# A change to a kernel

A Trainium2 kernel in raw Bass. Each change is traced through the code before it is run; then its result is given, and at the end why.

## The inputs

From the reference program:

~~~python
kernel_name = 'mk_seq_preln_d1_jaxref_r4_2e23f5'
_drawn_inputs = setup_inputs
def setup_inputs(seed: int=0):
    np.random.seed(seed)
    _w = jnp.asarray
    def _L0_attn_setup():
        import jax, jax.numpy as jnp
        import numpy as np
        B, T, D_MODEL, D_STATE = (8, 512, 256, 64)
        key = jax.random.key(seed)
        ks = jax.random.split(key, 10)
        def lecun(k, shape):
            fan_in = shape[0]
            return jax.random.normal(k, shape, dtype=jnp.float32) / jnp.sqrt(jnp.float32(fan_in))
        return {'x': jax.random.normal(ks[0], (B, T, D_MODEL), dtype=jnp.float32), 'W_in': lecun(ks[1], (D_MODEL, D_STATE)), 'b_in': jnp.zeros((D_STATE,), dtype=jnp.float32), 'W_gate': lecun(ks[2], (D_MODEL, D_MODEL)), 'b_gate': jnp.zeros((D_MODEL,), dtype=jnp.float32), 'W_out': lecun(ks[3], (D_MODEL, D_MODEL)), 'b_out': jnp.zeros((D_MODEL,), dtype=jnp.float32), 'A': lecun(ks[4], (D_STATE, D_STATE)) * 0.1, 'Bm': lecun(ks[5], (D_STATE, D_STATE)), 'C': lecun(ks[6], (D_MODEL, D_STATE)), 'D': lecun(ks[7], (D_MODEL, D_STATE))}
    _L0_attn_in = _L0_attn_setup()
    def _L0_ffn_setup():
        import jax, jax.numpy as jnp
        import numpy as np
        B, T, D, E = (4, 256, 256, 8)
        HD = 4 * D
        key = jax.random.key(seed)
        k1, k2, k3, k4 = jax.random.split(key, 4)
        std = 0.5 * D ** (-0.5)
        bound = 3.0 ** 0.5 * std
        x = jax.random.normal(k1, (B, T, D), dtype=jnp.float32)
        router_w = jax.random.normal(k2, (E, D), dtype=jnp.float32) * 0.02
        expert_fc = jax.random.uniform(k3, (E, D, HD), dtype=jnp.float32, minval=-bound, maxval=bound)
        expert_proj = jax.random.normal(k4, (E, D, HD), dtype=jnp.float32) * 0.02
        return {'x': x, 'router_w': router_w, 'expert_fc': expert_fc, 'expert_proj': expert_proj}
    _L0_ffn_in = _L0_ffn_setup()
    _d = {'L0_attn_x': _L0_attn_in['x'], 'L0_attn_W_in': _L0_attn_in['W_in'], 'L0_attn_b_in': _L0_attn_in['b_in'], 'L0_attn_W_gate': _L0_attn_in['W_gate'], 'L0_attn_b_gate': _L0_attn_in['b_gate'], 'L0_attn_W_out': _L0_attn_in['W_out'], 'L0_attn_b_out': _L0_attn_in['b_out'], 'L0_attn_A': _L0_attn_in['A'], 'L0_attn_Bm': _L0_attn_in['Bm'], 'L0_attn_C': _L0_attn_in['C'], 'L0_attn_D': _L0_attn_in['D'], 'L0_ffn_router_w': _L0_ffn_in['router_w'], 'L0_ffn_expert_fc': _L0_ffn_in['expert_fc'], 'L0_ffn_expert_proj': _L0_ffn_in['expert_proj']}
    _x0 = _d['L0_attn_x']
    _d['L0_attn_x'] = jax.random.normal(jax.random.fold_in(jax.random.key(seed), 1), (2, 2048, 256), dtype=_x0.dtype)
    del _x0
    return _d
def setup_inputs(seed=0):
    import zlib
    import numpy as np
    out = dict(_drawn_inputs(seed))
    spreads = {'L0_attn_b_in': (0.0, 0.1), 'L0_attn_b_gate': (0.0, 0.324), 'L0_attn_b_out': (0.0, 0.1)}
    factors = {}
    for name, (base, spread) in spreads.items():
        noise = np.random.default_rng([zlib.crc32(name.encode()), seed]).standard_normal(out[name].shape)
        drawn = base * np.exp(spread * noise) if base else spread * noise
        out[name] = jnp.asarray(drawn.astype(out[name].dtype))
    for name, factor in factors.items():
        out[name] = (out[name] * factor).astype(out[name].dtype)
    return out
~~~

## The kernel

This version passes the check below. Parts that the changes do not touch are left out, as marked.

~~~python
from contextlib import ExitStack
import concourse.bass as bass
from concourse import mybir
ALU = mybir.AluOpType
ACT = mybir.ActivationFunctionType
F32 = mybir.dt.float32
F32R = mybir.dt.float32r
I32 = mybir.dt.int32
# ... lines 9 to 19 stand in the diff
    NJ = P
    L = T // NJ
# ... lines 22 to 28 stand in the diff
    WC = KC * HD + HC * D
    EPS = 1e-5
# ... lines 31 to 34 left out
    with ExitStack() as ctx:
        def sem(name):
            return ctx.enter_context(nc.semaphore(name))
        def allocator(stack):
            def sb(name, shape, dt=F32):
                return stack.enter_context(nc.sbuf_tensor(name, shape, dt))
            return sb
        sb = allocator(ctx)
        rows = sb("rows", [P, NB, L, ROW])
# ... lines 44 to 47 left out
        ident = sb("ident", [P, P])
        ones = sb("ones", [P, P])
        tri = sb("tri", [P, P])
        eps_s = sb("eps_s", [P, 1])
# ... lines 52 to 54 left out
        prob = sb("prob", [P, NR, NE])
        pick = sb("pick", [P, NR, NE])
        onehot = sb("onehot", [P, NR, NE])
        count = [sb(f"count{n}", [P, NR, NE]) for n in range(2)]
# ... lines 59 to 64 stand in the diff
        base = sb("base", [P, NE])
        bounds = sb("bounds", [P, NE + 1], I32)
# ... lines 67 to 74 left out
        fetched = sb("fetched", [P, 2, ROW])
# ... lines 76 to 82 left out
        xe = gate_cols[:, 14 * TT:16 * TT].rearrange("p (h d) -> p h d", h=2)
        slot_v = gate_cols[:, 0:NR * NSLOT].rearrange("p (r s) -> p r s", r=NR)
        mixer = ExitStack()
        sb = allocator(mixer)
        hu = sb("hu", [P, L, BC])
# ... lines 88 to 117 stand in the diff
        var_sum = sb("var_sum", [P, L, NB])
        neg_mean = sb("neg_mean", [P, L, NB])
        var = sb("var", [P, L, NB])
        std = sb("std", [P, L, NB])
        rstd = sb("rstd", [P, L, NB])
# ... lines 123 to 128 left out
        sb = allocator(ctx)
        hid_h = sb("hid_h", [P, HC, TT], F32R)
        hid_l = sb("hid_l", [P, HC, TT], F32R)
        wh1 = sb("wh1", [P, WC], F32R)
        wl1 = sb("wl1", [P, WC], F32R)
# ... lines 134 to 143 stand in the diff
        s_const = sem("s_const")
        s_split = sem("s_split")
        s_pmm = sem("s_pmm")
# ... lines 147 to 152 stand in the diff
        s_xn = sem("s_xn")
        s_xt = sem("s_xt")
# ... lines 155 to 157 left out
        s_us = sem("s_us")
        s_g = sem("s_g")
        s_gs = sem("s_gs")
        s_e = sem("s_e")
# ... lines 162 to 171 left out
        s_x1 = sem("s_x1")
        s_bn = sem("s_bn")
        s_mv = sem("s_mv")
# ... lines 175 to 184 stand in the diff
        s_cnt = sem("s_cnt")
        s_hot = sem("s_hot")
# ... lines 187 to 204 left out
        s_res = sem("s_res")
        s_out = sem("s_out")
# ... lines 207 to 214 stand in the diff
                engine.wait_ge(s, value)
            engine.sem_inc(s_tick, 1)
        @block.sync
# ... lines 218 to 242 stand in the diff
            for q in range(4):
                sp.wait_ge(s_nm, (q + 1) * QI)
                sp.wait_ge(s_rc, (q + 1) * QI)
                sp.dma_start(scratch_rows[:, :, q * QI:(q + 1) * QI, :],
                             rows[:, :, q * QI:(q + 1) * QI, :]).then_inc(s_st, 16)
            with sp.Fori(0, NE - 1) as e:
                sp.wait_ge(s_wsd, e + 1)
# ... lines 250 to 255 left out
        def _(pool):
# ... lines 257 to 262 left out
            pool.wait_ge(s_const, 3)
            pool.tensor_copy(powers[:, L, :], ident[0:S, 0:S]).then_inc(s_const, 1)
            pool.memset(eps_s[:], EPS).then_inc(s_const, 1)
            pool.affine_select(out=tri[:], in_=ones[:], compare_op=ALU.is_gt, fill=0.0, base=0,
                               pattern=[[1, P]], channel_multiplier=-1).then_inc(s_const, 1)
            pool.iota(prefer[:], pattern=[[-1, NE]], base=NE, channel_multiplier=0,
                      allow_small_or_imprecise_dtypes=True).then_inc(s_const, 1)
            pool.iota(lane[:], pattern=[[1, P]], base=0, channel_multiplier=0,
# ... lines 271 to 282 stand in the diff
                    c = slice(n * HALF, (n + 1) * HALF)
                    pool.tensor_scalar(wh[par][:, c], wraw[:, c], 1.0, 0.0, ALU.mult, ALU.add).then_inc(s_wsh, 1)
            def low_weights(par, nth):
                pool.wait_ge(s_wsh, (nth + 1) * 2)
                c = slice(HALF, WC)
                pool.tensor_tensor(wl[par][:, c], wraw[:, c], wh[par][:, c].bitcast(F32),
                                   ALU.subtract).then_inc(s_wsp, 1)
            with pool.Fori(0, L) as i:
                pool.wait_ge(s_xn, i + 1)
                for b in range(NB):
# ... lines 293 to 298 stand in the diff
            pool.wait_ge(s_st, 16 * 4)
            pool.wait_ge(s_out, 32)
            def fetch(t):
                pool.tensor_copy(id_in[:], ids[:, bass.ds(t * 2, 2)]).then_inc(s_idc, 1)
# ... lines 303 to 348 left out
        def _(act):
            def copies(n, pairs):
                act.wait_ge(s_pmm, n)
                for dst, src in pairs:
                    last = act.copy(dst, src)
                last.then_inc(s_pcp, 1)
            for n, m in enumerate((1, 2, 4, 8)):
                new = bank[5][0:S, 0:m * S]
                pairs = [(powers[:, L - 2 * m:L - m, :].rearrange("p k s -> p (k s)"), new),
                         (pow_t[:, n, :], bank[2][0:S, 0:S])]
# ... lines 359 to 377 stand in the diff
                    act.wait_ge(s_g, i - 1)
                act.copy(xt_h[:, par, :, :].rearrange("p k c -> p (k c)"), bank[par][:, :]).then_inc(s_xth, 1)
            def block_a(i, par, free, more=True):
# ... lines 381 to 405 stand in the diff
                    act.copy(hu[0:S, bass.ds(i + 1, 1), 0:NJ].rearrange("p o c -> p (o c)"),
                             bank[2][0:S, 0:NJ]).then_inc(s_hs0, 1)
                if upto == 4 * L or 1 <= upto < L + 1:
                    act.wait_ge(s_mv, i)
                    if upto >= 3:
# ... lines 411 to 430 stand in the diff
                act.copy(xe_h[:].rearrange("p k c -> p (k c)"), bank[4][:, :]).then_inc(s_xeh, 1)
# ... lines 432 to 452 left out
        def _(pe):
            def three_pass(dst, lhs, rhs, start, stop):
                pe.matmul(dst, lhs[1], rhs[0], start=start, stop=False)
                pe.matmul(dst, lhs[0], rhs[1], start=False, stop=False)
                return pe.matmul(dst, lhs[0], rhs[0], start=False, stop=stop)
# ... lines 458 to 465 stand in the diff
                one(bank[5][0:S, 0:m * S], tr, powers[:, L - m:L, :].rearrange("p k s -> p (k s)"))
                one(bank[2][0:S, 0:S], powers[:, L - m, :], tr).then_inc(s_pmm, 1)
# ... lines 468 to 490 stand in the diff
                        last = pe.transpose(bank[par][:, k * BC + b * NJ:k * BC + (b + 1) * NJ],
                                            src[:, par, b, k * P:(k + 1) * P], ident[:])
                last.then_inc(done, 1)
            def turn_a(i, par, free):
                pe.wait_ge(s_xn, i + 1)
                if free:
                    pe.wait_ge(s_xtl, i - 1)
                turn(xn, par, s_xt)
            def block_a(i, par, nth):
                pe.wait_ge(s_xtl, i + 1)
# ... lines 501 to 508 stand in the diff
                for m in range(KC):
                    for k in range(KC):
                        w = (w_gate_h[:, k, m * P:(m + 1) * P], w_gate_l[:, k, m * P:(m + 1) * P])
                        last = three_pass(bank[3 + par][:, m * BC:(m + 1) * BC], w, xs(k), k == 0, k == KC - 1)
# ... lines 513 to 538 stand in the diff
            for r in range(4):
# ... lines 540 to 547 left out
            def block_b(i, par, upto=4 * L):
                live = lambda lo, hi: upto == 4 * L or lo <= upto < hi
# ... lines 550 to 569 left out
                if live(1, L + 1):
                    pe.wait_ge(s_yg, i)
                    if upto >= 2:
# ... lines 573 to 601 stand in the diff
            one(bank[0][:, 0:NE], tri[:], total)
            one(bank[1][:, 0:NE], ones[:], total).then_inc(s_cnt, 1)
            for r in range(NR):
                if r % (NR // 2) == 0:
                    pe.wait_ge(s_hot, 1 + r // (NR // 2))
# ... lines 607 to 619 left out
            with pe.Fori(0, NE // 2) as q:
                for par in range(2):
# ... lines 622 to 625 left out
                    with pe.Fori(first, end) as t:
# ... lines 627 to 651 left out
                            last = project(c)
# ... lines 653 to 682 stand in the diff
                for b in range(NB):
                    last = dve.tensor_scalar(xn[:, par, b, :],
                                             rows[:, b, bass.ds(i, 1), 0:D].rearrange("p o d -> p (o d)"),
                                             neg_mean[:, bass.ds(i, 1), b], rstd[:, bass.ds(i, 1), b],
                                             ALU.add, ALU.mult)
                last.then_inc(s_xn, 1)
            def low1(i, par):
                dve.wait_ge(s_xth, i + 1)
# ... lines 691 to 709 stand in the diff
            dve.tensor_copy(sums_t[:], bank67[:, :, 0:S]).then_inc(s_ecp, 1)
            for b in range(NB):
                dve.wait_ge(s_cmm, b + 1)
                dve.tensor_copy(carry[:, 0, b, :], bank[b][0:S, 0:NJ]).then_inc(s_ccp, 1)
# ... lines 714 to 736 left out
            def block_b(i, par, upto=4 * L):
                live = lambda lo, hi: upto == 4 * L or lo <= upto < hi
                if live(0, L - 1):
                    dve.wait_ge(s_h, i + 1)
                    dve.tensor_copy(hu[0:S, bass.ds(i + 1, 1), NJ:BC].rearrange("p o c -> p (o c)"),
                                    bank67[0:S, 1, 0:NJ]).then_inc(s_hs1, 1)
                if live(0, L):
# ... lines 744 to 746 left out
                    dve.tensor_tensor(yg[:, par, :, :], bank[3 + par][:, :].rearrange("p (m c) -> p m c", m=KC),
                                      gate[:, :, bass.ds(i, 1), :].rearrange("p m o c -> p m (o c)"),
# ... lines 749 to 770 stand in the diff
                                            rows[:, b, bass.ds(i - 1, 1), 0:D].rearrange("p o d -> p (o d)"))
                    last.then_inc(s_bn, 1)
                    wait_apart(dve, (s_bn, i))
                    for b in range(NB):
# ... lines 775 to 787 stand in the diff
                block_b(i, i % 2, i)
            chain = [0]
            def link(ins):
                chain[0] += 1
                ins.then_inc(s_rt, 1)
                dve.wait_ge(s_rt, chain[0])
            def over_e(v):
# ... lines 795 to 803 stand in the diff
            link(dve.tensor_reduce(rsum[:], prob[:], AX_X, ALU.add))
# ... lines 805 to 851 left out
            dve.tensor_scalar(ids[:], bank[2][:, 0:NSLOT], float(NTOK), None, ALU.add).then_inc(s_ids, 1)
            def prepare(t):
                dve.wait_ge(s_in, t * 32 + 32)
# ... lines 855 to 862 stand in the diff
                dve.tensor_tensor(xe_l[:].rearrange("p k c -> p (k c)"), bank[4][:, :],
                                  xe_h[:].rearrange("p k c -> p (k c)").bitcast(F32), ALU.subtract).then_inc(s_xel, 1)
# ... lines 865 to 910 left out
def kernel(**inputs):
# ... lines 912 to 915 left out
    g = {k: _np.asarray(v) for k, v in inputs.items()}
# ... lines 917 to 936 stand in the diff
    nc = _bacc.Bacc("TRN2", target_bir_lowering=False, num_devices=1)
    arrays, args = {}, []
    for name, a in lay.items():
        a = _np.ascontiguousarray(a)
        arrays[f"{name}_dram"] = a
        args.append(nc.dram_tensor(f"{name}_dram", a.shape, _mybir.dt.from_np(a.dtype), kind="ExternalInput").ap())
    nb, t, d = lay["x_in"].shape
    args.append(nc.dram_tensor("out_dram", (nb * t, d), _mybir.dt.float32, kind="ExternalOutput").ap())
# ... lines 945 to 947 left out
~~~

## The check

Each version is built for the chip and then run in the instruction-level simulator with its race detector on. The run must end, and the outputs must be finite and agree with the reference within bounds. A version can fail by a data race, a semaphore race, a deadlock, NaN or inf, wrong values, a read of memory that it has not written, or a refusal by the build. The simulator fills memory that was never written with NaN and refuses most reads of bytes that still belong to an earlier tile.

## Change 1, to the kernel above

~~~diff
--- before.py
+++ after.py
@@ -9,11 +9,10 @@
 U32 = mybir.dt.uint32
 AX_X = mybir.AxisListType.X
 P = 128
-def ssm_moe_kernel(nc, x, w_in, b_in, w_gate, b_gate, w_out, b_out, a_mat, ab_t, b_mat, c_t, d_t,
-                   router_t, fc, proj, out):
+def ssm_moe_kernel(nc, x, w_mix, w_gate, w_out, w_out_t, b_out, bias_cols, a_mat, ab, ab_t, cd_t, fc, proj, out):
     NB, T, D = x.shape
     S = a_mat.shape[0]
-    NE = router_t.shape[1]
+    NE = fc.shape[0]
     HD = fc.shape[3]
     KC = D // P
     HC = HD // P
@@ -22,7 +21,8 @@
     NR = NB * L
     NTOK = NB * T
     BC = NB * NJ
-    ROW = D + 2
+    CM, CS = D + NE, D + NE + 1
+    ROW = D + NE + 2
     TT = 2 * P
     NT = NTOK // TT + NE - 1
     NSLOT = 2 * (NT + 2)
@@ -59,6 +59,7 @@
         rmax = sb("rmax", [P, NR])
         rsum = sb("rsum", [P, NR])
         prefer = sb("prefer", [P, NE])
+        sums_r = sb("sums_r", [P, 2, NE])
         tiles_i = sb("tiles_i", [P, NE], I32)
         tiles = sb("tiles", [P, NE])
         ends = [sb(f"ends{n}", [P, NE]) for n in range(2)]
@@ -88,30 +89,29 @@
         xn = sb("xn", [P, 2, NB, D])
         xt_h = sb("xt_h", [P, 2, KC, BC], F32R)
         xt_l = sb("xt_l", [P, 2, KC, BC], F32R)
-        x2t = sb("x2t", [P, 2, KC, BC])
-        u_rows = sb("u_rows", [S, 2, BC])
+        mix = sb("mix", [P, 2, BC])
         yg = sb("yg", [P, 2, KC, BC])
-        w_in_s = sb("w_in_s", [P, KC, 2 * S])
-        w_in_h = sb("w_in_h", [P, KC, 2 * S], F32R)
-        w_in_l = sb("w_in_l", [P, KC, 2 * S], F32R)
+        w_mix_s = sb("w_mix_s", [P, KC, 2 * S])
+        w_mix_h = sb("w_mix_h", [P, KC, 2 * S], F32R)
+        w_mix_l = sb("w_mix_l", [P, KC, 2 * S], F32R)
         w_gate_s = sb("w_gate_s", [P, KC, D])
         w_gate_h = sb("w_gate_h", [P, KC, D], F32R)
         w_gate_l = sb("w_gate_l", [P, KC, D], F32R)
-        w_out_s = sb("w_out_s", [P, KC, D])
-        router_s = sb("router_s", [P, KC, NE])
-        b_in_s = sb("b_in_s", [P, 1])
-        b_gate_s = sb("b_gate_s", [P, KC])
+        w_ext = sb("w_ext", [P, KC, D + NE])
+        w_out_t_s = sb("w_out_t_s", [P, KC, D])
+        bias_s = sb("bias_s", [P, 1 + 2 * KC])
+        b_out_m = sb("b_out_m", [P, KC, P])
         b_out_s = sb("b_out_s", [P, D])
         ab_t_s = sb("ab_t_s", [S, 2 * S])
-        c_t_s = sb("c_t_s", [S, D])
-        d_t_s = sb("d_t_s", [P, D])
+        cd_t_s = sb("cd_t_s", [P, D])
         ycat = sb("ycat", [P, D])
         step_w = sb("step_w", [P, S])
         powers = sb("powers", [S, L + 1, S])
         pow_t = sb("pow_t", [S, 4, S])
         carry_w = sb("carry_w", [S, 10, S])
         carry_t = sb("carry_t", [S, 5, S])
-        chunk_w = sb("chunk_w", [S, L, S])
+        chunk_w = sb("chunk_w", [P, L, S])
+        router_term = sb("router_term", [P, NR, NE])
         stats = sb("stats", [P, L, NB, 6])
         mean_sum = sb("mean_sum", [P, L, NB])
         mean_dif = sb("mean_dif", [P, L, NB])
@@ -134,10 +134,13 @@
         wh, wl = [wh0, wh1], [wl0, wl1]
         lo_hot = wh1[:, 0:NR * P].rearrange("p (r c) -> p r c", r=NR)
         slot_r = wl1[:, 0:NR * NSLOT].rearrange("p (r s) -> p r s", r=NR)
-        bank = [ctx.enter_context(nc.psum_tensor(f"bank{n}", [P, 512], F32)) for n in range(6)]
+        bank01 = ctx.enter_context(nc.psum_tensor("bank01", [P, 2, 512], F32))
+        bank = [bank01[:, 0, :], bank01[:, 1, :]]
+        bank += [ctx.enter_context(nc.psum_tensor(f"bank{n}", [P, 512], F32)) for n in range(2, 6)]
         bank67 = ctx.enter_context(nc.psum_tensor("bank67", [P, 2, 512], F32))
         s_ab = sem("s_ab")
         s_x = [sem(f"s_xq{n}") for n in range(4)]
+        s_wa = sem("s_wa")
         s_wl = sem("s_wl")
         s_rawf = sem("s_rawf")
         s_rawp = sem("s_rawp")
@@ -147,6 +150,10 @@
         s_pcp = sem("s_pcp")
         s_yc = sem("s_yc")
         s_ycs = sem("s_ycs")
+        s_bm = sem("s_bm")
+        s_hu = sem("s_hu")
+        s_rx = sem("s_rx")
+        s_rp = sem("s_rp")
         s_bn0 = sem("s_bn0")
         s_stat = sem("s_stat")
         s_std = sem("s_std")
@@ -175,10 +182,6 @@
         s_nm = sem("s_nm")
         s_std2 = sem("s_std2")
         s_rc = sem("s_rc")
-        s_xn2 = sem("s_xn2")
-        s_xt2 = sem("s_xt2")
-        s_x2s = sem("s_x2s")
-        s_lg = sem("s_lg")
         s_st = sem("s_st")
         s_rt = sem("s_rt")
         s_exp = sem("s_exp")
@@ -207,8 +210,18 @@
         s_tick = sem("s_tick")
         block = ctx.enter_context(nc.Block())
         QI = L // 4
-        R_COUNT = 15
-        NWL = 16 * 13
+        EXP_COUNT = 5
+        R_COUNT = 18
+        ROUTER = rows[:, :, :, :].rearrange("p b i w -> p i b w")[:, :, :, D:D + NE]
+        NEG_MEAN2 = rows[:, :, :, :].rearrange("p b i w -> p i b w")[:, :, :, CM]
+        RSTD2 = rows[:, :, :, :].rearrange("p b i w -> p i b w")[:, :, :, CS]
+        def by_block(v):
+            return v.rearrange("p (i b) e -> p i b e", b=NB)
+        def all_e(v):
+            return v.unsqueeze(3).to_broadcast([P, L, NB, NE])
+        def all_rows(v):
+            return v.unsqueeze(1).unsqueeze(1).to_broadcast([P, L, NB, NE])
+        NWL = 16 * 5
         HALF = WC // 2
         def wait_apart(engine, *waits):
             for s, value in waits:
@@ -218,25 +231,21 @@
         def _(sp):
             sp.dma_start(ab_t_s[:], ab_t).then_inc(s_ab, 16)
             sp.dma_start(powers[:, L - 1, :], a_mat).then_inc(s_ab, 16)
-            for q in range(4):
+            def load_x(q):
                 for b in range(NB):
                     sp.dma_start(rows[:, b, q * QI:(q + 1) * QI, 0:D],
                                  x_rows[:, b, q * QI:(q + 1) * QI, :]).then_inc(s_x[q], 16)
-            for n in range(2):
-                sp.dma_start(w_in_s[:, :, n * S:(n + 1) * S],
-                             w_in.rearrange("(k p) s -> p k s", p=P)).then_inc(s_wl, 16)
-            sp.dma_start(w_gate_s[:], w_gate.rearrange("(k p) s -> p k s", p=P)).then_inc(s_wl, 16)
-            with nc.allow_non_contiguous_dma(reason="bias vectors"):
-                for n in range(2):
-                    sp.dma_start(b_in_s[n * S:(n + 1) * S, :],
-                                 b_in.rearrange("(p o) -> p o", o=1)).then_inc(s_wl, 16)
-                sp.dma_start(b_gate_s[:], b_gate.rearrange("(k p) -> p k", p=P)).then_inc(s_wl, 16)
-            sp.dma_start(c_t_s[:], c_t).then_inc(s_wl, 16)
-            sp.dma_start(d_t_s[S:2 * S, :], d_t).then_inc(s_wl, 16)
-            sp.dma_start(step_w[0:S, :], a_mat).then_inc(s_wl, 16)
-            sp.dma_start(step_w[S:2 * S, :], b_mat).then_inc(s_wl, 16)
-            sp.dma_start(w_out_s[:], w_out.rearrange("(k p) s -> p k s", p=P)).then_inc(s_wl, 16)
-            sp.dma_start(router_s[:], router_t.rearrange("(k p) s -> p k s", p=P)).then_inc(s_wl, 16)
+            load_x(0)
+            load_x(1)
+            sp.dma_start(w_mix_s[:], w_mix.rearrange("(k p) s -> p k s", p=P)).then_inc(s_wa, 16)
+            sp.dma_start(w_gate_s[:], w_gate.rearrange("(k p) s -> p k s", p=P)).then_inc(s_wa, 16)
+            sp.dma_start(bias_s[:], bias_cols).then_inc(s_wa, 16)
+            load_x(2)
+            load_x(3)
+            sp.dma_start(cd_t_s[:], cd_t).then_inc(s_wl, 16)
+            sp.dma_start(step_w[:], ab).then_inc(s_wl, 16)
+            sp.dma_start(w_ext[:, :, 0:D], w_out.rearrange("(k p) s -> p k s", p=P)).then_inc(s_wl, 16)
+            sp.dma_start(w_out_t_s[:], w_out_t.rearrange("(k p) s -> p k s", p=P)).then_inc(s_wl, 16)
             sp.dma_start(b_out_s[:], b_out.rearrange("(o d) -> o d", o=1).to_broadcast([P, D])).then_inc(s_wl, 16)
             sp.dma_start(wraw[:, 0:KC * HD], fc[0].rearrange("p k h -> p (k h)")).then_inc(s_rawf, 16)
             sp.dma_start(wraw[:, KC * HD:], proj[0].rearrange("p k d -> p (k d)")).then_inc(s_rawp, 16)
@@ -271,12 +280,14 @@
                       allow_small_or_imprecise_dtypes=True).then_inc(s_const, 1)
             pool.iota(token[:], pattern=[[1, L], [T, NB]], base=-NTOK, channel_multiplier=L,
                       allow_small_or_imprecise_dtypes=True).then_inc(s_const, 1)
-            pool.wait_ge(s_wl, NWL)
-            pool.tensor_scalar(w_in_h[:], w_in_s[:], 1.0, 0.0, ALU.mult, ALU.add).then_inc(s_split, 1)
+            pool.memset(chunk_w[0:S, :, :], 0.0).then_inc(s_const, 1)
+            pool.wait_ge(s_wa, 3 * 16)
+            pool.tensor_scalar(w_mix_h[:], w_mix_s[:], 1.0, 0.0, ALU.mult, ALU.add).then_inc(s_split, 1)
             pool.tensor_scalar(w_gate_h[:], w_gate_s[:], 1.0, 0.0, ALU.mult, ALU.add).then_inc(s_split, 1)
             pool.wait_ge(s_split, 2)
-            pool.tensor_tensor(w_in_l[:], w_in_s[:], w_in_h[:].bitcast(F32), ALU.subtract).then_inc(s_split, 1)
+            pool.tensor_tensor(w_mix_l[:], w_mix_s[:], w_mix_h[:].bitcast(F32), ALU.subtract).then_inc(s_split, 1)
             pool.tensor_tensor(w_gate_l[:], w_gate_s[:], w_gate_h[:].bitcast(F32), ALU.subtract).then_inc(s_split, 1)
+            pool.wait_ge(s_wl, NWL)
             def high_weights(par, nth):
                 for n, loaded in enumerate((s_rawf, s_rawp)):
                     wait_apart(pool, (loaded, (nth + 1) * 16))
@@ -293,6 +304,15 @@
                     row = rows[:, b, bass.ds(i, 1), 0:D].rearrange("p o d -> p (o d)")
                     last = pool.tensor_tensor(row, row, b_out_s[:], ALU.add)
                 last.then_inc(s_bias, 1)
+            pool.wait_ge(s_ycs, 1)
+            pool.wait_ge(s_rx, 1)
+            pool.tensor_tensor(by_block(router_term[:]), all_e(neg_mean[:]), all_rows(sums_r[:, 0, :]),
+                               ALU.mult).then_inc(s_rp, 1)
+            pool.tensor_tensor(ROUTER, ROUTER, all_e(std[:]), ALU.mult).then_inc(s_rp, 1)
+            pool.wait_ge(s_rp, 2)
+            pool.tensor_tensor(ROUTER, ROUTER, by_block(router_term[:]), ALU.subtract).then_inc(s_rp, 1)
+            pool.wait_ge(s_rp, 3)
+            pool.tensor_tensor(ROUTER, ROUTER, all_rows(sums_r[:, 1, :]), ALU.add).then_inc(s_rp, 1)
             high_weights(0, 0)
             low_weights(0, 0)
             pool.wait_ge(s_ids, 1)
@@ -359,19 +379,26 @@
                 if m == 8:
                     pairs.append((carry_w[:, 0, :], bank[5][0:S, 0:S]))
                 copies(n + 1, pairs)
-            copies(5, [(chunk_w[:, 0:8, :].rearrange("p k s -> p (k s)"), bank[0][0:S, :]),
-                       (chunk_w[:, 8:16, :].rearrange("p k s -> p (k s)"), bank[1][0:S, :])])
-            for r in range(3):
-                copies(6 + 2 * r, [(carry_w[:, 3 * r + 1, :], bank[5][0:S, 0:S]),
-                                   (carry_t[:, 2 * r, :], bank[2][0:S, 0:S])])
-                pairs = [(carry_w[:, 3 * r + 2:3 * r + 4, :].rearrange("p k s -> p (k s)"), bank[5][0:S, 0:2 * S])]
-                if r < 2:
-                    pairs.append((carry_t[:, 2 * r + 1, :], bank[2][0:S, 0:S]))
-                copies(7 + 2 * r, pairs)
+            def std1(half):
+                h = slice(half * L // 2, (half + 1) * L // 2)
+                act.wait_ge(s_stat, 7 * half + 6)
+                act.activation(std[:, h, :], var[:, h, :], ACT.Sqrt, bias=eps_s[:, 0:1]).then_inc(s_std, 1)
             act.wait_ge(s_const, 5)
-            act.wait_ge(s_stat, 6)
-            act.activation(std[:], var[:], ACT.Sqrt, bias=eps_s[:, 0:1]).then_inc(s_std, 1)
-            act.wait_ge(s_wl, NWL)
+            std1(0)
+            copies(5, [(chunk_w[S:2 * S, n * 8:(n + 1) * 8, :].rearrange("p k s -> p (k s)"),
+                        bank67[S:2 * S, n, :]) for n in range(2)])
+            act.wait_ge(s_wa, 3 * 16)
+            def carry_powers(n):
+                r = n // 2
+                if n % 2 == 0:
+                    copies(6 + n, [(carry_w[:, 3 * r + 1, :], bank[2][0:S, 0:S]),
+                                   (carry_t[:, 2 * r, :], bank[2][0:S, 2 * S:3 * S])])
+                else:
+                    pairs = [(carry_w[:, 3 * r + 2:3 * r + 4, :].rearrange("p k s -> p (k s)"),
+                              bank[2][0:S, 0:2 * S])]
+                    if r < 2:
+                        pairs.append((carry_t[:, 2 * r + 1, :], bank[2][0:S, 2 * S:3 * S]))
+                    copies(6 + n, pairs)
             def high1(i, par, free):
                 act.wait_ge(s_xt, i + 1)
                 if free:
@@ -381,25 +408,34 @@
                 act.wait_ge(s_u, i + 1)
                 if free:
                     act.wait_ge(s_e, i - 1)
-                act.activation(u_rows[:, par, :], bank[2][0:S, 0:BC], ACT.Identity, bias=b_in_s[0:S, 0:1])
-                act.activation(hu[S:2 * S, bass.ds(i, 1), :].rearrange("p o c -> p (o c)"), bank[2][S:2 * S, 0:BC],
-                               ACT.Identity, bias=b_in_s[S:2 * S, 0:1]).then_inc(s_us, 1)
+                    act.wait_ge(s_hu, i - 1)
+                act.activation(mix[:, par, :], bank[2][:, 0:BC], ACT.Identity, bias=bias_s[:, 0:1]).then_inc(s_us, 1)
                 if more:
                     high1(i + 1, 1 - par, free or par == 1)
                 act.wait_ge(s_g, i + 1)
                 for m in range(KC):
                     last = act.activation(gate[:, m, bass.ds(i, 1), :].rearrange("p o c -> p (o c)"),
                                           bank[3 + par][:, m * BC:(m + 1) * BC], ACT.Sigmoid,
-                                          bias=b_gate_s[:, m:m + 1])
+                                          bias=bias_s[:, 1 + m:2 + m])
                 last.then_inc(s_gs, 1)
             high1(0, 0, False)
-            block_a(0, 0, False)
-            block_a(1, 1, False)
-            with act.Fori(1, L // 2 - 1) as q:
+            for i in range(8):
+                block_a(i, i % 2, i >= 2)
+                if i < 6:
+                    carry_powers(i)
+                if i == 5:
+                    std1(1)
+            with act.Fori(4, L // 2 - 1) as q:
                 for par in range(2):
                     block_a(q * 2 + par, par, True)
             block_a(L - 2, 0, True)
             block_a(L - 1, 1, True, more=False)
+            act.wait_ge(s_e, L)
+            act.copy(ROUTER, bank[5][:, 0:NR * NE].rearrange("p (i b e) -> p i b e", b=NB, e=NE)).then_inc(s_rx, 1)
+            act.wait_ge(s_yc, 1)
+            act.copy(w_ext[:, :, D:D + NE], bank[3][:, D:D + KC * NE].rearrange("p (m e) -> p m e", e=NE))
+            act.copy(sums_r[:], bank[3][:, D + KC * NE:D + (KC + 2) * NE].rearrange("p (n e) -> p n e", e=NE))
+            act.copy(ycat[:], bank[3][:, 0:D]).then_inc(s_ycs, 1)
             def block_b(i, par, upto=4 * L):
                 if upto == 4 * L or upto < L - 1:
                     act.wait_ge(s_h, i + 1)
@@ -411,20 +447,14 @@
                         act.wait_ge(s_rc, i - 2)
                     act.activation(std2[:, 1 - par, :], mv2[:, 1 - par, :, 1], ACT.Sqrt,
                                    bias=eps_s[:, 0:1]).then_inc(s_std2, 1)
-                if upto == 4 * L or 3 <= upto < L + 3:
-                    act.wait_ge(s_xt2, i - 2)
-                    if upto >= 5:
-                        act.wait_ge(s_lg, i - 4)
-                    act.copy(x2t[:, 1 - par, :, :].rearrange("p k c -> p (k c)"),
-                             bank[1 - par][:, :]).then_inc(s_x2s, 1)
-            for i in range(6):
+            for i in range(4):
                 block_b(i, i % 2, i)
-            with act.Fori(3, L // 2 - 1) as q:
+            with act.Fori(2, L // 2 - 1) as q:
                 for par in range(2):
                     block_b(q * 2 + par, par)
-            for i in range(L - 2, L + 3):
+            for i in range(L - 2, L + 1):
                 block_b(i, i % 2, i)
-            act.wait_ge(s_rt, 2)
+            act.wait_ge(s_rt, EXP_COUNT)
             act.activation(prob[:], prob[:], ACT.Exp).then_inc(s_exp, 1)
             def high_x(t):
                 act.wait_ge(s_xet, t + 1)
@@ -458,8 +488,7 @@
             def one(dst, lhs, rhs):
                 return pe.matmul(dst, lhs, rhs, start=True, stop=True)
             pe.wait_ge(s_ab, 32)
-            at, bt = ab_t_s[:, 0:S], ab_t_s[:, S:2 * S]
-            tr = at
+            tr = ab_t_s[:, 0:S]
             for n, m in enumerate((1, 2, 4, 8)):
                 if n:
                     pe.wait_ge(s_pcp, n)
@@ -468,23 +497,25 @@
                 tr = pow_t[:, n, :]
             pe.wait_ge(s_pcp, 4)
             pe.wait_ge(s_const, 4)
-            one(bank[0][0:S, :], bt, powers[:, 1:9, :].rearrange("p k s -> p (k s)"))
-            one(bank[1][0:S, :], bt, powers[:, 9:17, :].rearrange("p k s -> p (k s)")).then_inc(s_pmm, 1)
-            for r in range(3):
-                b1, b2 = carry_w[:, 3 * r, :], carry_w[:, 3 * r + 1, :]
+            for n in range(2):
+                last = one(bank67[:, n, :], ab_t_s[:],
+                           powers[:, 1 + 8 * n:9 + 8 * n, :].rearrange("p k s -> p (k s)"))
+            last.then_inc(s_pmm, 1)
+            def carry_powers(n):
+                r = n // 2
+                tr = pow_t[:, 3, :] if r == 0 else carry_t[:, 2 * r - 1, :]
                 t2 = carry_t[:, 2 * r, :]
-                if r:
-                    pe.wait_ge(s_pcp, 5 + 2 * r)
-                one(bank[5][0:S, 0:S], tr, b1)
-                one(bank[2][0:S, 0:S], b1, tr).then_inc(s_pmm, 1)
-                pe.wait_ge(s_pcp, 6 + 2 * r)
-                last = one(bank[5][0:S, 0:2 * S], t2, carry_w[:, 3 * r:3 * r + 2, :].rearrange("p k s -> p (k s)"))
-                if r < 2:
-                    last = one(bank[2][0:S, 0:S], b2, t2)
-                    tr = carry_t[:, 2 * r + 1, :]
+                if n:
+                    pe.wait_ge(s_pcp, 5 + n)
+                if n % 2 == 0:
+                    one(bank[2][0:S, 0:S], tr, carry_w[:, 3 * r, :])
+                    last = one(bank[2][0:S, 2 * S:3 * S], carry_w[:, 3 * r, :], tr)
+                else:
+                    last = one(bank[2][0:S, 0:2 * S], t2,
+                               carry_w[:, 3 * r:3 * r + 2, :].rearrange("p k s -> p (k s)"))
+                    if r < 2:
+                        last = one(bank[2][0:S, 2 * S:3 * S], carry_w[:, 3 * r + 1, :], t2)
                 last.then_inc(s_pmm, 1)
-            pe.wait_ge(s_wl, NWL)
-            one(bank[3][:, 0:D], ab_t_s[:], c_t_s[:]).then_inc(s_yc, 1)
             def turn(src, par, done):
                 for k in range(KC):
                     for b in range(NB):
@@ -501,8 +532,10 @@
                 xs = lambda k: (xt_h[:, par, k, :], xt_l[:, par, k, :])
                 if nth:
                     pe.wait_ge(s_us, i)
+                if 1 <= nth <= 6:
+                    pe.wait_ge(s_pcp, 5 + nth)
                 for k in range(KC):
-                    last = three_pass(bank[2][:, 0:BC], (w_in_h[:, k, :], w_in_l[:, k, :]), xs(k), k == 0, k == KC - 1)
+                    last = three_pass(bank[2][:, 0:BC], (w_mix_h[:, k, :], w_mix_l[:, k, :]), xs(k), k == 0, k == KC - 1)
                 last.then_inc(s_u, 1)
                 if nth >= 2:
                     pe.wait_ge(s_gs, i - 1)
@@ -513,26 +546,45 @@
                 last.then_inc(s_g, 1)
                 pe.wait_ge(s_us, i + 1)
                 for b in range(NB):
-                    last = pe.matmul(bank67[:, b, 0:S], u_rows[:, par, b * NJ:(b + 1) * NJ],
+                    pe.transpose(bank[5][:, bass.ds(i * (NB * NE) + b * NE, NE)],
+                                 mix[0:NE, par, b * NJ:(b + 1) * NJ], ident[0:NE, 0:NE])
+                for b in range(NB):
+                    last = pe.matmul(bank67[:, b, 0:S], mix[:, par, b * NJ:(b + 1) * NJ],
                                      chunk_w[:, bass.ds(i, 1), :].rearrange("p o s -> p (o s)"),
                                      start=(nth == 0), stop=(nth == L - 1))
                 last.then_inc(s_e, 1)
             pe.wait_ge(s_split, 4)
-            pe.wait_ge(s_pcp, 11)
             turn_a(0, 0, False)
             turn_a(1, 1, False)
-            pe.wait_ge(s_ycs, 2)
-            block_a(0, 0, 0)
-            turn_a(2, 0, True)
-            block_a(1, 1, 1)
-            with pe.Fori(1, L // 2 - 1) as q:
+            pe.wait_ge(s_pcp, 5)
+            pe.wait_ge(s_const, 10)
+            for i in range(8):
+                if i:
+                    turn_a(i + 1, (i + 1) % 2, True)
+                block_a(i, i % 2, i)
+                if i < 6:
+                    carry_powers(i)
+            with pe.Fori(4, L // 2 - 1) as q:
                 for par in range(2):
                     i = q * 2 + par
                     turn_a(i + 1, 1 - par, True)
-                    block_a(i, par, 2)
+                    block_a(i, par, 7)
             turn_a(L - 1, 1, True)
             block_a(L - 2, 0, L - 2)
             block_a(L - 1, 1, L - 1)
+            pe.wait_ge(s_wl, NWL)
+            pe.wait_ge(s_gs, L)
+            pe.wait_ge(s_bm, 1)
+            router = [w_mix_s[:, k, 0:NE] for k in range(KC)]
+            pe.matmul(bank[3][:, 0:D], ab_t_s[:], cd_t_s[0:S, :], start=True, stop=False)
+            pe.matmul(bank[3][:, 0:D], ident[S:2 * S, :], cd_t_s[S:2 * S, :], start=False, stop=True)
+            stationary = [[w_out_t_s[:, k, m * P:(m + 1) * P] for k in range(KC)] for m in range(KC)]
+            stationary += [[ones[:]] * KC, [b_out_m[:, k, :] for k in range(KC)]]
+            for n, lhs in enumerate(stationary):
+                for k in range(KC):
+                    last = pe.matmul(bank[3][:, D + n * NE:D + (n + 1) * NE], lhs[k], router[k],
+                                     start=(k == 0), stop=(k == KC - 1))
+            last.then_inc(s_yc, 1)
             pe.wait_ge(s_ecp, 1)
             for b in range(NB):
                 pe.transpose(bank[b][0:S, 0:NJ], sums_t[:, b, :], ident[:]).then_inc(s_cmm, 1)
@@ -573,29 +625,16 @@
                         pe.wait_ge(s_x1, i - 1)
                     for b in range(NB):
                         for m in range(KC):
-                            last = pe.matmul(bank[5][:, b * D:(b + 1) * D], yg[:, 1 - par, m, b * NJ:(b + 1) * NJ],
-                                             w_out_s[:, m, :], start=(m == 0), stop=(m == KC - 1))
+                            last = pe.matmul(bank01[:, b, 0:D + NE], yg[:, 1 - par, m, b * NJ:(b + 1) * NJ],
+                                             w_ext[:, m, :], start=(m == 0), stop=(m == KC - 1))
                     last.then_inc(s_o, 1)
-                if live(3, L + 3):
-                    pe.wait_ge(s_xn2, i - 2)
-                    if upto >= 5:
-                        pe.wait_ge(s_x2s, i - 4)
-                    turn(xn, 1 - par, s_xt2)
-                if live(4, L + 4):
-                    pe.wait_ge(s_x2s, i - 3)
-                    for b in range(NB):
-                        for k in range(KC):
-                            last = pe.matmul(bank67[:, 0, bass.ds(i * (NB * NE) + (b * NE - 4 * NB * NE), NE)],
-                                             x2t[:, par, k, b * NJ:(b + 1) * NJ], router_s[:, k, :],
-                                             start=(k == 0), stop=(k == KC - 1))
-                    last.then_inc(s_lg, 1)
-            pe.wait_ge(s_ycs, 2)
-            for i in range(6):
+            pe.wait_ge(s_ycs, 1)
+            for i in range(4):
                 block_b(i, i % 2, i)
-            with pe.Fori(3, L // 2 - 1) as q:
+            with pe.Fori(2, L // 2 - 1) as q:
                 for par in range(2):
                     block_b(q * 2 + par, par)
-            for i in range(L - 2, L + 4):
+            for i in range(L - 2, L + 1):
                 block_b(i, i % 2, i)
             pe.wait_ge(s_rt, R_COUNT)
             total = count[1][:, NR - 1, :]
@@ -653,30 +692,37 @@
                         last.then_inc(s_pj, 1)
         @block.vector
         def _(dve):
-            for q in range(4):
+            def statistics(i):
+                for b in range(NB):
+                    last = dve.bn_stats(stats[:, bass.ds(i, 1), b, :].rearrange("p o s -> p (o s)"),
+                                        rows[:, b, bass.ds(i, 1), 0:D].rearrange("p o d -> p (o d)"))
+                last.then_inc(s_bn0, 1)
+            def variance(half):
+                h = slice(half * L // 2, (half + 1) * L // 2)
+                st, done = stats[:, h, :, :], 7 * half
+                dve.wait_ge(s_bn0, (half + 1) * L // 2)
+                dve.tensor_tensor(mean_sum[:, h, :], st[:, :, :, 1], st[:, :, :, 4], ALU.add).then_inc(s_stat, 1)
+                dve.tensor_tensor(mean_dif[:, h, :], st[:, :, :, 1], st[:, :, :, 4], ALU.subtract).then_inc(s_stat, 1)
+                dve.tensor_tensor(var_sum[:, h, :], st[:, :, :, 2], st[:, :, :, 5], ALU.add).then_inc(s_stat, 1)
+                dve.wait_ge(s_stat, done + 3)
+                dve.tensor_scalar(neg_mean[:, h, :], mean_sum[:, h, :], -0.5, None, ALU.mult).then_inc(s_stat, 1)
+                dve.scalar_tensor_tensor(out=mean_dif[:, h, :], in0=mean_dif[:, h, :], scalar=0.25,
+                                         in1=mean_dif[:, h, :], op0=ALU.mult, op1=ALU.mult).then_inc(s_stat, 1)
+                dve.wait_ge(s_stat, done + 5)
+                dve.scalar_tensor_tensor(out=var[:, h, :], in0=var_sum[:, h, :], scalar=1.0 / D,
+                                         in1=mean_dif[:, h, :], op0=ALU.mult, op1=ALU.add).then_inc(s_stat, 1)
+            def inverse(half):
+                h = slice(half * L // 2, (half + 1) * L // 2)
+                dve.wait_ge(s_std, half + 1)
+                dve.reciprocal(rstd[:, h, :], std[:, h, :]).then_inc(s_stat, 1)
+                dve.wait_ge(s_stat, 7 * half + 7)
+            for q in range(2):
                 dve.wait_ge(s_x[q], 16 * NB)
-                with dve.Fori(q * QI, (q + 1) * QI) as i:
-                    for b in range(NB):
-                        last = dve.bn_stats(stats[:, bass.ds(i, 1), b, :].rearrange("p o s -> p (o s)"),
-                                            rows[:, b, bass.ds(i, 1), 0:D].rearrange("p o d -> p (o d)"))
-                    last.then_inc(s_bn0, 1)
-            dve.wait_ge(s_bn0, L)
-            dve.tensor_tensor(mean_sum[:], stats[:, :, :, 1], stats[:, :, :, 4], ALU.add).then_inc(s_stat, 1)
-            dve.tensor_tensor(mean_dif[:], stats[:, :, :, 1], stats[:, :, :, 4], ALU.subtract).then_inc(s_stat, 1)
-            dve.tensor_tensor(var_sum[:], stats[:, :, :, 2], stats[:, :, :, 5], ALU.add).then_inc(s_stat, 1)
-            dve.wait_ge(s_stat, 3)
-            dve.tensor_scalar(neg_mean[:], mean_sum[:], -0.5, None, ALU.mult).then_inc(s_stat, 1)
-            dve.scalar_tensor_tensor(out=mean_dif[:], in0=mean_dif[:], scalar=0.25, in1=mean_dif[:],
-                                     op0=ALU.mult, op1=ALU.mult).then_inc(s_stat, 1)
-            dve.wait_ge(s_stat, 5)
-            dve.scalar_tensor_tensor(out=var[:], in0=var_sum[:], scalar=1.0 / D, in1=mean_dif[:],
-                                     op0=ALU.mult, op1=ALU.add).then_inc(s_stat, 1)
-            dve.wait_ge(s_std, 1)
-            dve.reciprocal(rstd[:], std[:]).then_inc(s_stat, 1)
-            dve.wait_ge(s_yc, 1)
-            dve.tensor_copy(ycat[0:S, :], bank[3][0:S, 0:D]).then_inc(s_ycs, 1)
-            dve.tensor_tensor(ycat[S:2 * S, :], bank[3][S:2 * S, 0:D], d_t_s[S:2 * S, :], ALU.add).then_inc(s_ycs, 1)
-            dve.wait_ge(s_stat, 7)
+                with dve.Fori(q * QI // 2, (q + 1) * QI // 2) as n:
+                    statistics(n * 2)
+                    statistics(n * 2 + 1)
+            variance(0)
+            inverse(0)
             def norm1(i, par, free):
                 if free:
                     dve.wait_ge(s_xt, i - 1)
@@ -691,19 +737,41 @@
                 dve.tensor_tensor(xt_l[:, par, :, :].rearrange("p k c -> p (k c)"), bank[par][:, :],
                                   xt_h[:, par, :, :].rearrange("p k c -> p (k c)").bitcast(F32),
                                   ALU.subtract).then_inc(s_xtl, 1)
+            def place_u(i, par):
+                dve.wait_ge(s_us, i + 1)
+                dve.tensor_copy(hu[S:2 * S, bass.ds(i, 1), :].rearrange("p o c -> p (o c)"),
+                                mix[S:2 * S, par, :]).then_inc(s_hu, 1)
             norm1(0, 0, False)
             norm1(1, 1, False)
             low1(0, 0)
-            norm1(2, 0, True)
-            low1(1, 1)
-            with dve.Fori(1, L // 2 - 1) as q:
+            for i in range(1, 8):
+                norm1(i + 1, (i + 1) % 2, True)
+                low1(i, i % 2)
+                place_u(i - 1, (i - 1) % 2)
+                if i <= 4:
+                    if i % 2:
+                        dve.wait_ge(s_x[2 + i // 2], 16 * NB)
+                    statistics(L // 2 + 2 * i - 2)
+                    statistics(L // 2 + 2 * i - 1)
+                elif i == 5:
+                    variance(1)
+                elif i == 6:
+                    inverse(1)
+            with dve.Fori(4, L // 2 - 1) as q:
                 for par in range(2):
                     i = q * 2 + par
                     norm1(i + 1, 1 - par, True)
                     low1(i, par)
+                    place_u(i - 1, 1 - par)
             norm1(L - 1, 1, True)
             low1(L - 2, 0)
+            place_u(L - 3, 1)
             low1(L - 1, 1)
+            place_u(L - 2, 0)
+            for k in range(KC):
+                last = dve.tensor_scalar(b_out_m[:, k, :], ones[:], bias_s[:, 1 + KC + k:2 + KC + k], None, ALU.mult)
+            last.then_inc(s_bm, 1)
+            place_u(L - 1, 1)
             dve.memset(hu[0:S, 0, 0:1], 0.0)
             dve.memset(hu[0:S, 0, NJ:NJ + 1], 0.0)
             dve.wait_ge(s_e, L)
@@ -749,22 +817,15 @@
                                       ALU.mult).then_inc(s_yg, 1)
                 if live(2, L + 2):
                     dve.wait_ge(s_std2, i - 1)
-                    dve.reciprocal(rows[:, :, bass.ds(i - 2, 1), D + 1].rearrange("p b o -> p (b o)"),
+                    dve.reciprocal(rows[:, :, bass.ds(i - 2, 1), CS].rearrange("p b o -> p (b o)"),
                                    std2[:, par, :]).then_inc(s_rc, 1)
-                    dve.wait_ge(s_rc, i - 1)
-                    if upto >= 4:
-                        dve.wait_ge(s_xt2, i - 3)
-                    for b in range(NB):
-                        row = rows[:, b, bass.ds(i - 2, 1), :].rearrange("p o w -> p (o w)")
-                        last = dve.tensor_scalar(xn[:, par, b, :], row[:, 0:D], row[:, D:D + 1],
-                                                 row[:, D + 1:D + 2], ALU.add, ALU.mult)
-                    last.then_inc(s_xn2, 1)
                 if live(1, L + 1):
                     dve.wait_ge(s_o, i)
                     dve.wait_ge(s_bias, i)
-                    x1 = rows[:, :, bass.ds(i - 1, 1), 0:D].rearrange("p b o d -> p b (o d)")
-                    dve.tensor_tensor(x1, bank[5][:, :].rearrange("p (b d) -> p b d", b=NB), x1,
-                                      ALU.add).then_inc(s_x1, 1)
+                    if upto == 1:
+                        dve.wait_ge(s_rp, 4)
+                    x1 = rows[:, :, bass.ds(i - 1, 1), 0:CM].rearrange("p b o d -> p b (o d)")
+                    dve.tensor_tensor(x1, bank01[:, :, 0:CM], x1, ALU.add).then_inc(s_x1, 1)
                     wait_apart(dve, (s_x1, i))
                     for b in range(NB):
                         last = dve.bn_stats(stats2[:, 1 - par, b, :],
@@ -775,13 +836,13 @@
                         last = dve.bn_aggr(mv2[:, 1 - par, b, :], stats2[:, 1 - par, b, :])
                     last.then_inc(s_mv, 1)
                     dve.wait_ge(s_mv, i)
-                    dve.tensor_scalar(rows[:, :, bass.ds(i - 1, 1), D].rearrange("p b o -> p (b o)"),
+                    dve.tensor_scalar(rows[:, :, bass.ds(i - 1, 1), CM].rearrange("p b o -> p (b o)"),
                                       mv2[:, 1 - par, :, 0], -1.0, None, ALU.mult).then_inc(s_nm, 1)
-            for i in range(6):
+            for i in range(4):
                 block_b(i, i % 2, i)
                 if i == 0:
                     low_weights(0, 0)
-            with dve.Fori(3, L // 2 - 1) as q:
+            with dve.Fori(2, L // 2 - 1) as q:
                 for par in range(2):
                     block_b(q * 2 + par, par)
             for i in range(L - 2, L + 2):
@@ -795,9 +856,14 @@
                 return v.unsqueeze(2).to_broadcast([P, NR, NE])
             def over_r(v):
                 return v.unsqueeze(1).to_broadcast([P, NR, NE])
-            dve.wait_ge(s_lg, L)
+            dve.wait_ge(s_nm, L)
+            dve.wait_ge(s_rc, L)
+            dve.wait_ge(s_x1, L)
             dve.wait_ge(s_const, 9)
-            logits = bank67[:, 0, 0:NR * NE].rearrange("p (r e) -> p r e", e=NE)
+            logits = pick[:]
+            link(dve.tensor_tensor(by_block(onehot[:]), all_e(NEG_MEAN2), all_rows(sums_r[:, 0, :]), ALU.mult))
+            link(dve.tensor_tensor(by_block(prob[:]), ROUTER, by_block(onehot[:]), ALU.add))
+            link(dve.tensor_tensor(by_block(logits), by_block(prob[:]), all_e(RSTD2), ALU.mult))
             link(dve.tensor_reduce(rmax[:], logits, AX_X, ALU.max))
             link(dve.tensor_tensor(prob[:], logits, over_e(rmax[:]), ALU.subtract))
             dve.wait_ge(s_exp, 1)
@@ -855,8 +921,8 @@
                 dve.tensor_copy(kept[:, bass.ds(t % 2, 1), :, :].rearrange("p o h d -> p (o h) d"),
                                 fetched[:, :, 0:D])
                 for h in range(2):
-                    last = dve.tensor_scalar(xe[:, h, :], fetched[:, h, 0:D], fetched[:, h, D:D + 1],
-                                             fetched[:, h, D + 1:D + 2], ALU.add, ALU.mult)
+                    last = dve.tensor_scalar(xe[:, h, :], fetched[:, h, 0:D], fetched[:, h, CM:CM + 1],
+                                             fetched[:, h, CS:CS + 1], ALU.add, ALU.mult)
                 last.then_inc(s_xe, 1)
             def low_x(t):
                 dve.wait_ge(s_xeh, t + 1)
@@ -917,20 +983,23 @@
     fc = g["L0_ffn_expert_fc"]
     pj = g["L0_ffn_expert_proj"]
     ne, d, hd = fc.shape
+    w_in, router = g["L0_attn_W_in"], g["L0_ffn_router_w"]
+    state = w_in.shape[1]
+    gap = _np.zeros((d, state - ne), w_in.dtype)
+    b_in, b_gate, b_out = (g["L0_attn_" + n] for n in ("b_in", "b_gate", "b_out"))
     lay = {
         "x_in": g["L0_attn_x"],
-        "w_in": g["L0_attn_W_in"],
-        "b_in": g["L0_attn_b_in"],
+        "w_mix": _np.concatenate([router.T, gap, w_in], axis=1),
         "w_gate": g["L0_attn_W_gate"],
-        "b_gate": g["L0_attn_b_gate"],
         "w_out": g["L0_attn_W_out"],
-        "b_out": g["L0_attn_b_out"],
+        "w_out_t": g["L0_attn_W_out"].T,
+        "b_out": b_out,
+        "bias_cols": _np.concatenate([_np.concatenate([_np.zeros_like(b_in), b_in])[:, None],
+                                      b_gate.reshape(-1, P).T, b_out.reshape(-1, P).T], axis=1),
         "a_mat": g["L0_attn_A"],
+        "ab": _np.concatenate([g["L0_attn_A"], g["L0_attn_Bm"]], axis=0),
         "ab_t": _np.concatenate([g["L0_attn_A"].T, g["L0_attn_Bm"].T], axis=1),
-        "b_mat": g["L0_attn_Bm"],
-        "c_t": g["L0_attn_C"].T,
-        "d_t": g["L0_attn_D"].T,
-        "router_t": g["L0_ffn_router_w"].T,
+        "cd_t": _np.concatenate([g["L0_attn_C"].T, g["L0_attn_D"].T], axis=0),
         "fc": fc.reshape(ne, d // P, P, hd).transpose(0, 2, 1, 3),
         "proj": pj.transpose(0, 2, 1).reshape(ne, hd // P, P, d).transpose(0, 2, 1, 3),
     }
~~~

### Trace

1. Hunks in order.
- Signature, `ROW = D + NE + 2`, `CM`/`CS`: row width 258 becomes 266.
- Buffers: `sums_r`, `mix`, `w_mix_*`, `w_ext`, `w_out_t_s`, `bias_s`, `b_out_m`, `cd_t_s`, `router_term` in; `x2t`, `u_rows`, `router_s`, `c_t_s`, `d_t_s` out; `chunk_w` spans 128 partitions.
- PSUM: `bank01` joins banks 0 and 1.
- Semaphores: `s_wa`, `s_bm`, `s_hu`, `s_rx`, `s_rp` in; four out. `EXP_COUNT = 5`, `R_COUNT = 18`, `NWL = 80`.
- SP: loads reordered.
- Pool: `chunk_w` memset, four ROUTER operations.
- ACT and PE: carry powers interleaved with `block_a`, logits transposed into bank 5, weights folded in bank 3, output projection in `bank01`.
- DVE: statistics in halves, `place_u`, a wider `x1`, logits finished from `rows`.
- Host: new layout arrays.

2. Host order. `lay` yields x_in, w_mix, w_gate, w_out, w_out_t, b_out, bias_cols, a_mat, ab, ab_t, cd_t, fc, proj, the signature's order. `w_mix` is 8 + 56 + 64 = 128 columns. `bias_cols` is 1 + 2 + 2 = 5 columns, matching `1 + 2 * KC`.

3. Load counts. `s_wa` gets three DMAs, 48; `s_wl` gets cd_t, step_w, w_ext, w_out_t, b_out, 80. Both waits ask for the full sum, so each means every load has landed.

4. Is the algebra right? Rows 0:8 of `mix` are router·xn, with zero bias. ROUTER becomes std·l − neg_mean·sum + router·b_out, which is router·(x + b_out). `w_ext[:, :, D:]` holds W_out·router: stationary `w_out_t_s[:, k, m*P:(m+1)*P]` contracts d_out with `router[k]`. Adding `bank01[:, :, 0:CM]` gives router·x1; then −mean2·sum and ×rstd2 give the logits. `ones` and `b_out_m` stationaries give the two sums on every partition. `bank[3][:, 0:D]` gets [A·Cᵀ; B·Cᵀ], then `ident[S:2*S, :]` adds Dᵀ on rows 64 to 127. The identity holds.

5. Could zero rows of `chunk_w` spoil the sums? Gap rows of `mix` are exact zeros and the logits rows meet the memset. Pool's increments: 3 earlier, then powers 4, eps 5, tri 6, prefer 7, lane 8, token 9, memset 10. `pe.wait_ge(s_const, 10)` stands before `block_a(0)`; rows 64:128 come with `s_pcp` 5, also awaited.

6. Bank 2 is shared by the u product and the carry powers. In `block_a(n)` PE waits `s_us, i + 1` before `carry_powers(n)` writes; `block_a(n+1)` waits `s_pcp, 5 + nth`. With nth = 1 that is 6, the copy of carry 0; with nth = 6 it is 11, the last. At nth = 7 all six are already copied. ACT's `copies(6 + n)` meets `s_pmm` 5 + n + 1. The `tr` choice, `pow_t[:, 3]` then `carry_t[:, 2r-1]`, matches the old chain.

7. Split statistics. Half 0: `s_bn0` 8, `s_stat` 6, ACT `std1(0)`, reciprocal 7. DVE trips i = 1..4 cover rows 8..15; i = 1 waits `s_x[2]`, i = 3 waits `s_x[3]`. `variance(1)` reaches 13, `std1(1)` waits 7 + 6 = 13, `inverse(1)` makes 14. The first user is `norm1(8)` at i = 7.

8. Does that wait cycle? At i = 6 DVE waits `s_std` 2, which ACT issues after `block_a(5)` and `carry_powers(5)`. Those need PE `turn_a(6)`, hence `norm1(6)`, issued at i = 5, and `low1(5)`, also at i = 5. Neither needs DVE past its wait, so no cycle. In the loop, trip 10: `low1(10)` needs `high1(10)`, inside ACT's `block_a(9)`; PE's `block_a(9)` needs `low1(9)`, already issued. At the tail `block_a(15)` needs `low1(15)`, which precedes `place_u(14)`.

9. `mix` reuse. ACT writes slot par of trip i after `s_e, i - 1` and `s_hu, i - 1`: PE's transposes and sums and DVE's copy of trip i − 2 are finished. Transposes precede the incrementing matmul, and PE matmuls complete in program order as the Trainium skill's TensorE page states. `hu` rows 64:128 now come from DVE; PE's later read follows `s_ecp`, raised by a DVE instruction behind the last `place_u`.

10. Bank 5. Trip i writes columns 16i to 16i + 15, 256 in all. Earlier power reads are closed by `s_pcp` 4. ACT reads after `s_e, L`. The carry scan that follows on PE is left out; its banks cannot be checked against this ACT read or the bank 3 read.

11. Bank 3. PE waits `s_gs, L` and `s_bm, 1`; groups open one after another, each closed before the next start, so cleared bits harm nothing (the Trainium skill's PSUM rule concerns two open groups). The pair with K = 64 on rows 0:64 and then 64:128 accumulates into one bank from different row tiles. That page reports collisions on silicon when such writes overlap; same-queue program order is what the printed code offers. This remains a residual concern rather than a shown failure. ACT copies after `s_yc`; PE's `block_b` waits `s_ycs, 1`.

12. ROUTER ordering: Pool waits `s_ycs` and `s_rx`, then `s_rp` 2 and 3 between dependent operations. DVE's first `x1`, at upto == 1, waits `s_rp, 4` after `s_bias`. Strided views have three free dimensions i, b, e, all in SBUF, as Pool needs. Pool's delay before `high_weights(0, 0)` depends on ACT, on PE and on DVE work issued before its `low_weights` (`low1`, `place_u`, `s_bm`), so DVE's `low_weights` at i = 0 is eventually served.

13. `block_b`. Removed `s_xt2`, `s_x2s`, `s_xn2`, `s_lg` waits guarded the second transposes and the logits products, which are no longer made there. `bank01` is rewritten after `s_x1, i - 1`. ACT trips are 0..3, 4..13, 14..16, so `s_std2` reaches 16; DVE runs to 17, `s_rc` 16. ACT at trip 3 overwrites `std2[0]` after `s_rc` 1, DVE's trip 2. `mv2` reuse is closed by `dve.wait_ge(s_std2, i - 1)`.

14. Routing. Three new links plus reduce and subtract make 5, equal to `EXP_COUNT`; 15 + 3 = 18. `pick` now holds the logits; whether the omitted lines read them after rewriting `pick` is not visible. Space: +1024 `rows`, +2048 `w_out_t_s`, +1024 `b_out_m`, +1024 `router_term`, −4096 `x2t`, −1024 `d_t_s`, with `mix` replacing `u_rows` and small rest: near +136 bytes, total unavailable.

15. Forecast. No printed line yields a fault. The riskiest access is DVE's 264-column `x1` over columns Pool has just rewritten, closed by `dve.wait_ge(s_rp, 4)`. Remaining doubt lies in the omitted carry scan against banks 3 and 5, and in the two row tiles of bank 3. A pass is expected.

Verdict before the run: it passes the check (chance of passing: 77 in 100).

### Result

The version failed with a data race.

~~~text
PsumBankConflict: PSUM bank conflict (core 0): PE WRITE(bank3) and the earlier PE WRITE(bank3) both use PSUM bank 3, partitions 0-31, and nothing orders them: the earlier instruction is PE instruction #438 and engine PE is only synchronized with PE instructions through #433. PSUM collision: two Tensor Engine matmuls from different row tiles (stationary operands at SBUF partitions 0 and 64, tiling mode 64x128) write the same PSUM bank quadrant (partitions 0-127 and 0-127) without ordering. The PE array runs different row tiles of one tiling mode concurrently; on trn2 this is NRT error 1004 (PSUM_COLLISION) at 4 or more fp32 columns per matmul and silently wrong sums at 1-2 columns.
Prior Instruction I-1521 :  PE Matmult wait:S[s_bm]>=1 out=[dt.float32@bank3_set:[[512, 128], [1, 256]]] in=[dt.float32@cd_t_s_set:[[256, 64], [1, 256]], dt.float32@ab_t_s_set:[[128, 64], [1, 128]]] start_tensor_calc=True stop_tensor_calc=False tile_size=(64, 128) tile_position=(0, 0) 
Current Instruction I-1522 :  PE Matmult out=[dt.float32@bank3_set:[[512, 128], [1, 256]]] in=[dt.float32@cd_t_s_set+16384:[[256, 64], [1, 256]], dt.float32@ident_set+8192:[[128, 64], [1, 128]]] start_tensor_calc=False stop_tensor_calc=True tile_size=(64, 128) tile_position=(64, 0) 
~~~

## Trying a fix

Step 11 names the pair: I-1521 at `tile_position=(0, 0)` and I-1522 at `(64, 0)` both write bank 3; #438 exceeds the synchronized #433. The added `ident[S:2 * S, :]` matmul triggers it. The first matmul's completion must be awaited; another printed pair is not visible.

~~~diff
--- before.py
+++ after.py
@@ -151,4 +151,5 @@
         s_yc = sem("s_yc")
         s_ycs = sem("s_ycs")
+        s_ycm = sem("s_ycm")
         s_bm = sem("s_bm")
         s_hu = sem("s_hu")
@@ -577,5 +578,6 @@
             pe.wait_ge(s_bm, 1)
             router = [w_mix_s[:, k, 0:NE] for k in range(KC)]
-            pe.matmul(bank[3][:, 0:D], ab_t_s[:], cd_t_s[0:S, :], start=True, stop=False)
+            pe.matmul(bank[3][:, 0:D], ab_t_s[:], cd_t_s[0:S, :], start=True, stop=False).then_inc(s_ycm, 1)
+            pe.wait_ge(s_ycm, 1)
             pe.matmul(bank[3][:, 0:D], ident[S:2 * S, :], cd_t_s[S:2 * S, :], start=False, stop=True)
             stationary = [[w_out_t_s[:, k, m * P:(m + 1) * P] for k in range(KC)] for m in range(KC)]
~~~

The increment belongs to the first matmul, so PE starts the row-64 tile only after that write is complete. The accumulation flags and operands stay as they were. `s_ycm` is fresh, is raised once and needs no other engine, so no cycle or changed count arises. The remaining risk is a fault that this stop hid, chiefly in the left-out carry scan or in the routing, neither of which this run reached. A pass is more likely than not. Chance of passing: 77 in 100.

The patched version passed the check.

The patched version passed, so the wait on `s_ycm` orders the two bank 3 matmuls and no fault behind them showed in this run; it was not run on a chip. The patch cures the fault: the second row tile starts only after the first has completed. It gives up the overlap of those two matmuls and takes one more semaphore; nothing of the change is undone.

## Why change 1 failed

The deciding rule is in the message and in the Trainium skill's PSUM page: different row tiles may not access one bank at the same time, and software must synchronize them. Before the change, one matmul, `one(bank[3][:, 0:D], ab_t_s[:], c_t_s[:])`, wrote these columns, and DVE added Dᵀ from `d_t_s` after `s_yc`.

A chip would be harmed: that page reports error 1004 for such writes at 4 or more fp32 columns, and these have 256.

The trace in hindsight. Step 11 found the pair, named its row tiles and recalled the collisions on silicon, then set it aside as "a residual concern rather than a shown failure" because "same-queue program order is what the printed code offers". Queue order is not enough here: the PSUM page leaves the synchronization of different row tiles to software. The slices `[0:S, :]` and `ident[S:2*S, :]` show the two tiles, and no wait separates the lines. That settled a failure before the run.

Step 11's opening remark on closed groups concerns cleared bits and has no bearing on the collision. Step 15's "No printed line yields a fault" is therefore false: it ranked the `s_rp` access as riskiest and kept the row tiles only as doubt.

To carry over. When two matmuls of one tiling mode take their operands from different row tiles (here partitions 0 and 64, K = 64) and write one PSUM bank and quadrant, in one accumulation or in two, PE queue order does not separate their writes. The second needs a wait that follows the completion of the first, or an explicit drain between the two.
